# A change to a kernel

A Trainium2 kernel in raw Bass. Each change is traced through the code before it is run; then its result is given, and at the end why.

## The inputs

The reference program's inputs, by name, type and shape:

~~~text
L0_attn_hidden_states: float32 [2, 4096, 512]
L0_attn_Wq: float32 [512, 512]
L0_attn_Wk: float32 [512, 512]
L0_attn_Wv: float32 [512, 512]
L0_attn_Wb: float32 [512, 4]
L0_attn_conv_q_w: float32 [512, 4]
L0_attn_conv_k_w: float32 [512, 4]
L0_attn_conv_v_w: float32 [512, 4]
L0_attn_ms_w3: float32 [512, 3]
L0_attn_ms_w15: float32 [512, 15]
L0_attn_ms_w31: float32 [512, 31]
L0_attn_kernel_mix_w: float32 [384, 128]
L0_attn_channel_mixer_w: float32 [512, 512]
L0_attn_fusion_w1: float32 [524, 1024]
L0_attn_fusion_b1: float32 [1024]
L0_attn_fusion_w2: float32 [1024, 12]
L0_attn_fusion_b2: float32 [12]
L0_attn_o_norm_w: float32 [128]
L0_attn_Wo: float32 [512, 512]
L0_ffn_W_r: float32 [512, 512]
L0_ffn_W_k: float32 [512, 512]
L0_ffn_W_v: float32 [512, 512]
L0_ffn_mu_r: float32 [512]
L0_ffn_mu_k: float32 [512]
~~~

## The kernel

This version passes the check below. Parts that the changes do not touch are left out, as marked.

~~~python
from contextlib import ExitStack
import concourse.bass as bass
from concourse import mybir
F32 = mybir.dt.float32
BF16 = mybir.dt.bfloat16
ALU = mybir.AluOpType
ACT = mybir.ActivationFunctionType
AX = mybir.AxisListType
P = 128
H = 4
D = H * P
NB = 2
W = NB * P
CB = D // P
HID = 2 * D
HB = HID // P
TAPS = (3, 15, 31)
SK = 4
SH = SK - 1
VH = max(TAPS) - 1
NF = 3 * H
PARTS = 3
NROW = PARTS * PARTS * NF
Q = 32
LEVELS = [1 << i for i in range(5)]
# ... lines 26 to 31 stand in the diff
C_PART = C_IDQ + Q
C_ONES = C_PART + PARTS
# ... lines 34 to 36 left out
N_CST = C_HALF + 2
class Signal:
    def __init__(self, sem, n):
        self.sem, self.n = sem, n
    def upto(self, s, i=None):
        return self.sem, s * self.n + (self.n if i is None else i + 1)
class Chain:
    def __init__(self, sem):
        self.sem, self.n = sem, 0
# ... lines 46 to 52 left out
def build(nc, x, out, w):
    NS = x.shape[1] // P
    with ExitStack() as ctx:
        def sb(name, *shape, dtype=F32):
            return ctx.enter_context(nc.sbuf_tensor(name, list(shape), dtype))
        def bank(name):
            return ctx.enter_context(nc.psum_tensor(name, [P, 512], F32))
        def signal(name, n=1):
            return Signal(ctx.enter_context(nc.semaphore(name)), n)
        def semaphore(name):
            return ctx.enter_context(nc.semaphore(name))
        wq, wk, wv = (sb(n, P, CB, D) for n in ("wq", "wk", "wv"))
        wr, wfk, wfv = (sb(n, P, CB, D) for n in ("wr", "wfk", "wfv"))
        cm, wo = sb("cm", P, CB, D), sb("wo", P, CB, D)
        w1 = sb("w1", P, CB, HID)
        w1x = sb("w1x", NROW, HID, dtype=BF16)
        km = sb("km", P, 3, P)
        w2 = sb("w2", P, HB, Q)
        b1 = sb("b1", P, HB)
        b2 = sb("b2", P, NF)
        wb = sb("wb", P, CB, Q)
        onw = sb("onw", P, 1)
        mu = sb("mu", P, 2, CB)
        cw = sb("cw", P, 3, CB, SK)
        mw = sb("mw", P, sum(TAPS) * CB)
        cst = sb("cst", P, N_CST)
# ... lines 79 to 93 left out
        def ones_of(i):
            one = cst[:, C_IDQ:C_IDQ + Q].rearrange("p (n k) -> p n k", k=2)[:, :, i]
            return one[:, None, :].broadcast_to([P, NB * H, Q // 2])
# ... lines 97 to 112 stand in the diff
        S = sb("S", P, NB, D)
        dl = sb("dl", P, NB, D)
        my = [sb(f"my{i}", P, 3, W) for i in range(2)]
        ym = sb("ym", P, CB, W)
        ms = sb("ms", P, NB, D)
# ... lines 118 to 122 left out
        bqT, lgT = sb("bqT", P, W), sb("lgT", P, W)
        bt, gt, g = sb("bt", P, NB, H), sb("gt", P, NB, H), sb("g", P, NB, H)
        ft, ftT = sb("ft", P, NB, NF), sb("ftT", NROW, W, dtype=BF16)
        fparts, frest = sb("fparts", P, NB, PARTS, PARTS, NF, dtype=BF16), sb("frest", P, NB, NF)
# ... lines 127 to 133 stand in the diff
        dense = [bank(f"dense{i}") for i in range(2)]
        cell = [bank(f"cell{b}") for b in range(NB)]
# ... lines 136 to 146 left out
        def bank_heads(t):
            return t[:, :].rearrange("p (h d) -> p h d", h=H)
        def by_batch(t):
            return t.rearrange("p (b t) -> p b t", b=NB)
        def rows(r):
# ... lines 152 to 154 left out
        def hs(h):
            return slice(h * P, (h + 1) * P)
        def part(i):
            return fparts[:, :, :, i, :]
        def over(t):
            return t[:, :, None, :].broadcast_to([P, NB, PARTS, NF])
        def quarter(t, r, o=0):
# ... lines 162 to 170 stand in the diff
        projected, raw_done = signal("projected", 6), signal("raw_done", 6)
        raw_halo, v_halo = signal("raw_halo", 6), signal("v_halo")
        first_tap, convolved, silu_done = signal("first_tap", 6), signal("convolved", 12), signal("silu_done", 6)
        q_squared, bq_mm, bq_copied, bq_turned, bq_done = (
            signal("q_squared"), signal("bq_mm"), signal("bq_copied"), signal("bq_turned"), signal("bq_done"))
        tok_turned, tok_copied, tok_done = (
# ... lines 177 to 186 left out
        X_done, Wh_mm, Wh_done, Xh_mm, X_full = (
# ... lines 188 to 193 left out
        kTu_mm, S_done = signal("kTu_mm", NB), signal("S_done", NB)
        shifted = signal("shifted")
        x_diff, mixed_in = signal("x_diff"), signal("mixed_in", 2 * CB)
        key_mm, key_relu, key_done = signal("key_mm", 2), signal("key_relu", 2), signal("key_done", 2)
        gate_mm, gate_tanh, value_mm, gated, residual = (
            signal("gate_mm", NB), signal("gate_tanh", NB), signal("value_mm", NB), signal("gated", NB),
            signal("residual", NB))
        tap_zero, taps_done = signal("tap_zero", H), signal("taps_done", 3 * H)
# ... lines 202 to 209 left out
        v_part, ms_part, d_part = signal("v_part", NB), signal("ms_part", NB), signal("d_part", NB)
        o_two, o_all, o_sq, o_mean, o_inv, o_normed = (
            signal(n, NB) for n in ("o_two", "o_all", "o_sq", "o_mean", "o_inv", "o_normed"))
        oT_mm, oT_done, att_mm, xb_done = (
# ... lines 214 to 284 stand in the diff
                e.wait_ge(*x_var.upto(s))
# ... lines 286 to 288 left out
            def norms_q(s):
                e.wait_ge(*bq_done.upto(s))
                e.tensor_scalar(q2[:, :, :], bq[:, :, H:2 * H], 1.0, 1e-6, ALU.mult, ALU.add).then_inc(q2_done.sem, 1)
# ... lines 292 to 300 left out
            def invert_o(s, b):
                e.wait_ge(*o_sq.upto(s, b))
                e.tensor_scalar(oe[:, b, :], so[:, b, :], 1.0 / P, 1e-5, ALU.mult, ALU.add).then_inc(o_mean.sem, 1)
                e.wait_ge(*o_mean.upto(s, b))
                if s:
                    e.wait_ge(*o_normed.upto(s - 1, b))
# ... lines 307 to 318 stand in the diff
                    deviation(i)
# ... lines 320 to 325 left out
                if k:
# ... lines 327 to 333 stand in the diff
                    e.wait_ge(*bq_done.upto(s - 1))
                elif s:
                    e.wait_ge(*raw_done.upto(s - 1, 5))
                for c in range(CB):
# ... lines 338 to 343 stand in the diff
                if pair >= 2:
                    e.wait_ge(*raw_done.upto(s, pair - 2))
                for c in range(2):
                    for k in range(CB):
# ... lines 348 to 350 left out
            def beta_and_q_norm(s):
# ... lines 352 to 358 left out
                i.then_inc(bq_mm.sem, 1)
# ... lines 360 to 364 left out
            def turn_tokens(s, n):
                j, b = divmod(n, NB)
                e.wait_ge(*silu_done.upto(s, 3 + 2 * j))
                if n:
                    e.wait_ge(*tok_done.upto(s, n - 1))
# ... lines 370 to 376 stand in the diff
                e.wait_ge(*silu_done.upto(s, 3))
# ... lines 378 to 463 left out
            def state(s, b):
                e.wait_ge(*o_done.upto(s, b))
                for h in range(H):
# ... lines 467 to 472 stand in the diff
                for c in range(2):
                    for k in range(CB):
                        i = e.matmul(dense[pair][:, c * W:(c + 1) * W], wfk[:, k, hs(2 * pair + c)], xk[:, k, :],
# ... lines 476 to 481 stand in the diff
                    e.wait_ge(*gated.upto(s, 0))
                for k in range(CB):
                    i = e.matmul(dense[0][:, :], xr[:, k, hs(b)], wr[:, k, :], start=(k == 0), stop=(k == CB - 1))
                i.then_inc(gate_mm.sem, 1)
                e.wait_ge(*key_done.upto(s))
                for k in range(CB):
# ... lines 488 to 493 stand in the diff
                elif s:
                    e.wait_ge(*l_bias.upto(s - 1))
                for p in range(3):
# ... lines 497 to 513 stand in the diff
                    e.wait_ge(*hid_done.upto(s, pair - 2))
                for c in range(2):
                    o = dense[pair % 2][:, c * W:(c + 1) * W]
                    for k in range(CB):
                        e.matmul(by_batch(o), w1[:, k, hs(2 * pair + c)], xsh[s % 2][:, k, :, 1:1 + P], start=(k == 0),
                                 stop=False)
                    e.wait_ge(*f_done.upto(s))
# ... lines 521 to 526 stand in the diff
                    i = e.matmul(s_lgT[j * Q:(j + 1) * Q, :], w2[:, m, :], hd[m], start=(half == 0), stop=(half == 1))
# ... lines 528 to 533 left out
            def turn_o(s, b):
                e.wait_ge(*o_normed.upto(s, b))
                e.wait_ge(*hid_done.upto(s, HB // 2 - 2 + b))
                for h in range(H):
# ... lines 538 to 552 stand in the diff
                if k:
# ... lines 554 to 638 left out
                if k:
                    inverse_W(i - 1, 5)
                    inverse_Z(i - 1, 5)
# ... lines 642 to 648 stand in the diff
                             scale=rstd[:, b:b + 1]).then_inc(x_normed.sem, 1)
            def copy_xnT(s, b):
                e.wait_ge(*x_turned.upto(s, b))
                if s >= 2:
                    e.wait_ge(*hid_mm.upto(s - 2))
                    e.wait_ge(*mixed_in.upto(s - 2))
                    e.wait_ge(*bq_mm.upto(s - 2))
                e.copy(xsh[s % 2][:, :, b, 1:1 + P], bank_heads(front[b])).then_inc(xnT_done.sem, 1)
            def shift(s):
# ... lines 658 to 662 left out
                e.copy(xsh[s % 2][:, :, :, 0:1], xsh[1 - s % 2][:, :, :, P:P + 1]).then_inc(shifted.sem, 1)
            def take_raw_halo(s, pair):
# ... lines 665 to 669 left out
                e.copy(r[:, :, :, 0:SH], r[:, :, :, P:P + SH]).then_inc(raw_halo.sem, 1)
            def copy_raw(s, pair):
# ... lines 672 to 674 left out
                for c in range(2):
                    i = e.copy(raw[pair][:, c, :, SH:SH + P], by_batch(front[pair % 2][:, c * W:(c + 1) * W]))
                i.then_inc(raw_done.sem, 1)
# ... lines 678 to 690 stand in the diff
                    e.wait_ge(*o_mm.upto(s - 1))
                    e.wait_ge(*qk_mm.upto(s - 1))
                    e.wait_ge(*q_squared.upto(s - 1))
# ... lines 694 to 712 stand in the diff
                j, b = divmod(n, NB)
                tok = (ktok, vtok)[j]
                e.wait_ge(*tok_turned.upto(s, n))
                if s:
                    e.wait_ge(*(kTu_mm, v_part)[j].upto(s - 1, b))
                e.copy(tok[:, b, :], turn[:, :]).then_inc(tok_copied.sem, 1)
# ... lines 719 to 727 left out
                i.then_inc(tok_done.sem, 1)
            def copy_beta(s):
                e.wait_ge(*bq_mm.upto(s))
                if s:
                    e.wait_ge(*bq_turned.upto(s - 1))
                e.copy(bqT[:, :], s_bqT).then_inc(bq_copied.sem, 1)
            def tanh_beta(s):
# ... lines 735 to 737 left out
                e.copy(bq[:, :, :], s_bq.rearrange("p (b n) -> p b n", b=NB)).then_inc(bq_done.sem, 1)
# ... lines 739 to 741 left out
                e.activation(bt[:, :, :], bq[:, :, 0:H], ACT.Tanh, scale=0.5).then_inc(beta_tanh.sem, 1)
            def odd_ones(s):
# ... lines 744 to 747 left out
                e.copy(each_head(Yq).rearrange("p j (n k) -> p j n k", k=2)[:, :, :, 1], ones_of(1)).then_inc(ones_in.sem, 1)
# ... lines 749 to 756 stand in the diff
            def scale_v(s, b):
                e.wait_ge(*tok_done.upto(s, NB + b))
# ... lines 759 to 775 left out
            def copy_W(s):
                e.wait_ge(*W_mm.upto(s))
                e.wait_ge(*Z_mm.upto(s, NL - 2))
                e.activation(Wq[:, :, :, :].rearrange("p b h q -> p (b h q)"), inv[:, 0:W], ACT.Copy,
                             scale=-1.0).then_inc(Wo_done.sem, 1)
            def join_X(s):
# ... lines 782 to 788 left out
                e.copy(each_head(YW)[rows(1), :, 0:Q], z[rows(1), :, :]).then_inc(X_done.sem, 1)
            def copy_half_W(s):
                e.wait_ge(*Wh_mm.upto(s))
                if s:
                    e.wait_ge(*Xh_mm.upto(s - 1))
                e.activation(each_head(YW)[HP:P, :, :], inv[HP:P, :].rearrange("p (j q) -> p j q", q=HP), ACT.Copy,
                             scale=-1.0).then_inc(Wh_done.sem, 1)
            def join_half_X(s):
                e.wait_ge(*Xh_mm.upto(s))
                e.copy(X[0:HP, :, :].rearrange("p b (h d) -> p (b h) d", h=H)[:, :, HP:P],
# ... lines 799 to 804 stand in the diff
                for h in range(H):
# ... lines 806 to 811 stand in the diff
                    e.wait_ge(*o_normed.upto(s - 1, b))
                    e.wait_ge(*f_rest.upto(s - 1))
                for h in range(H):
                    i = e.activation(dl[:, b, hs(h)], cell[b][:, hs(h)], ACT.Copy, scale=rq[:, b, h:h + 1])
# ... lines 816 to 821 left out
            def relu_key(s, pair):
                e.wait_ge(*key_mm.upto(s, pair))
                e.wait_ge(*mixed_in.upto(s))
                e.activation(ka[:, 2 * pair:2 * pair + 2, :], dense[pair][:, :].rearrange("p (c w) -> p c w", c=2),
                             ACT.Relu).then_inc(key_relu.sem, 1)
# ... lines 827 to 833 stand in the diff
                    e.wait_ge(*residual.upto(s, 0))
                elif s:
# ... lines 836 to 850 stand in the diff
                e.wait_ge(*mix_mm.upto(s, h))
                if s and h == 0:
# ... lines 853 to 861 stand in the diff
                for h in range(H):
                    i = e.activation(dense[b][:, hs(h)], dense[b][:, hs(h)], ACT.Abs, accum_out=ft[:, b, h:h + 1])
                i.then_inc(ms_done.sem, 1)
            def feature_high(s):
                e.wait_ge(*ms_done.upto(s))
                e.wait_ge(*o_done.upto(s))
                e.wait_ge(*tok_done.upto(s))
                if s:
                    e.wait_ge(*f_turned.upto(s - 1))
                e.copy(part(0), over(ft)).then_inc(f_high.sem, 1)
            def feature_mid(s):
# ... lines 873 to 875 left out
                e.copy(part(1), over(frest)).then_inc(f_mid.sem, 1)
            def copy_features(s):
                e.wait_ge(*f_turned.upto(s))
                if s:
                    e.wait_ge(*hid_mm.upto(s - 1))
# ... lines 881 to 886 stand in the diff
                for c in range(2):
                    m = 2 * pair + c
                    i = e.activation(hd[m], dense[pair % 2][:, c * W:(c + 1) * W], ACT.Gelu, bias=b1[:, m:m + 1])
                i.then_inc(hid_done.sem, 1)
            def copy_logits(s):
# ... lines 892 to 894 left out
                e.copy(lgT[:, :], s_lgT).then_inc(lgT_done.sem, 1)
# ... lines 896 to 898 left out
            def weigh_v(s, b):
                e.wait_ge(*gates.upto(s))
                e.wait_ge(*tok_done.upto(s, NB + b))
# ... lines 902 to 924 left out
            def normalize_o(s, b):
                e.wait_ge(*o_inv.upto(s, b))
                for h in range(H):
                    i = e.activation(dl[:, b, hs(h)], dl[:, b, hs(h)], ACT.Copy, scale=rro[:, b, h:h + 1])
# ... lines 929 to 942 stand in the diff
                    scale_v(i - 2, 1)
# ... lines 944 to 1065 left out
                    copy_oT(i - 2, 1)
                if f:
# ... lines 1068 to 1074 stand in the diff
                    nonlocal done
# ... lines 1076 to 1094 stand in the diff
                e.wait_ge(xa_in, s * 16 + 16)
                for b in range(NB):
# ... lines 1097 to 1102 left out
            def mean_shift(s):
                e.wait_ge(*x_rstd.upto(s))
# ... lines 1105 to 1116 stand in the diff
                                                   ALU.add)
                        if t < SK - 1:
# ... lines 1119 to 1121 left out
            def beta_half(s):
                e.wait_ge(*beta_tanh.upto(s))
                e.tensor_scalar(gt[:, :, :], bt[:, :, :], 0.5, 0.5, ALU.mult, ALU.add).then_inc(beta_done.sem, 1)
            def norms_two(s):
                e.wait_ge(*tok_done.upto(s, NB - 1))
                if s:
                    e.wait_ge(*norms.upto(s - 1))
                e.tensor_scalar(k2[:, :, :], nk[:, :, :], 1e-6, None, ALU.add).then_inc(k2_done.sem, 1)
# ... lines 1130 to 1132 left out
            def gains(s):
# ... lines 1134 to 1139 left out
                e.tensor_tensor(g[:, :, :], gt[:, :, :], rk[:, :, :], ALU.mult).then_inc(gain.sem, 1)
            def make_aT(s, b):
# ... lines 1142 to 1144 left out
                e.tensor_tensor(heads(aT, b), bank_heads(cell[b]), mask(C_UPI), ALU.mult).then_inc(aT_done.sem, 1)
# ... lines 1146 to 1155 left out
            def mask_W(s, l):
# ... lines 1157 to 1160 left out
                src = inv[:, 0:P].rearrange("p (j n k) -> p j n k", j=NB * H, k=k)
                e.tensor_tensor(w_view(k), src, level_mask(l), ALU.mult).then_inc(W_done.sem, 1)
            def step_Y(s, l):
                k = LEVELS[l]
                yv = evens(Yq[:, :, :, :], k)
                if l == 0:
                    e.wait_ge(*W_done.upto(s, 0))
                    e.wait_ge(*ones_in.upto(s))
                    e.tensor_tensor(yv, ones_of(0)[:, :, :, None], w_view(k), ALU.subtract).then_inc(Y_done.sem, 1)
                else:
                    e.wait_ge(*Z_mm.upto(s, l - 1))
                    src = inv[:, W:W + P].rearrange("p (j n k) -> p j n k", j=NB * H, k=k)
                    e.tensor_tensor(yv, yv, src, ALU.subtract).then_inc(Y_done.sem, 1)
            def subtract_state(s, b):
                e.wait_ge(*kS_mm[b].upto(s))
                e.wait_ge(*v_scaled[b].upto(s))
                e.tensor_tensor(y[:, b, :], y[:, b, :], cell[b][:, :], ALU.subtract).then_inc(y_done[b].sem, 1)
            def add_state(s, b):
# ... lines 1179 to 1184 stand in the diff
                    e.wait_ge(*key_mm.upto(s - 1))
                    e.wait_ge(*gate_mm.upto(s - 1))
# ... lines 1187 to 1189 left out
                e.tensor_tensor(dx, xs[:, :, :, 1:1 + P], xs[:, :, :, 0:P], ALU.subtract).then_inc(x_diff.sem, 1)
                e.wait_ge(*x_diff.upto(s))
                for j, dst in enumerate((xr, xk)):
                    for c in range(CB):
                        e.scalar_tensor_tensor(by_batch(dst[:, c, :]), dx[:, c, :, :], mu[:, j, c:c + 1],
                                               xs[:, c, :, 0:P], ALU.mult, ALU.add).then_inc(mixed_in.sem, 1)
            def gate_value(s, b):
                e.wait_ge(*gate_tanh.upto(s, b))
                e.wait_ge(*value_mm.upto(s, b))
                e.scalar_tensor_tensor(th[:, :], th[:, :], 1.0, dense[1][:, :], ALU.add,
# ... lines 1200 to 1205 stand in the diff
                    else:
# ... lines 1207 to 1213 stand in the diff
                        i.then_inc(taps_done.sem, 1)
            def feature_rest(s):
# ... lines 1216 to 1218 left out
                e.tensor_tensor(frest[:, :, :], ft[:, :, :], fparts[:, :, 0, 0, :], ALU.subtract).then_inc(f_rest.sem, 1)
            def feature_low(s):
                e.wait_ge(*f_mid.upto(s))
                if s:
                    e.wait_ge(*f_turned.upto(s - 1))
# ... lines 1224 to 1229 stand in the diff
                e.tensor_tensor(lg[:, :, :, :].rearrange("p b h r -> p b (h r)"),
                                s_lg.rearrange("p (b n) -> p b n", b=NB),
                                b2[:, None, :].broadcast_to([P, NB, NF]), ALU.add).then_inc(l_bias.sem, 1)
                e.wait_ge(*l_bias.upto(s))
                e.tensor_reduce(mx[:, :], l3, AX.X, ALU.max).then_inc(l_max.sem, 1)
                e.wait_ge(*l_max.upto(s))
                e.tensor_tensor(l3, l3, mx[:, :, None].broadcast_to([P, NB * H, 3]), ALU.subtract).then_inc(l_sub.sem, 1)
            def softmax_rest(s):
                e.wait_ge(*l_exp.upto(s))
                e.tensor_reduce(sm[:, :], l3, AX.X, ALU.add).then_inc(l_sum.sem, 1)
# ... lines 1240 to 1246 left out
                e.tensor_tensor(gw[:, :, :, :].rearrange("p b h r -> p (b h) r"), l3,
                                rs[:, :, None].broadcast_to([P, NB * H, 3]), ALU.mult).then_inc(gates.sem, 1)
            def add_two(s, b):
                e.wait_ge(*d_part.upto(s, b))
                e.wait_ge(*ms_part.upto(s, b))
                e.tensor_tensor(dl[:, b, :], dl[:, b, :], ms[:, b, :], ALU.add).then_inc(o_two.sem, 1)
            def add_three(s, b):
                e.wait_ge(*o_two.upto(s, b))
                e.wait_ge(*v_part.upto(s, b))
                e.tensor_tensor(dl[:, b, :], dl[:, b, :], y[:, b, :], ALU.add).then_inc(o_all.sem, 1)
# ... lines 1257 to 1267 stand in the diff
                    taps(i - 2, 3, 44, 46)
                    taps(i - 2, 3, 47, 48)
# ... lines 1270 to 1509 left out
                if k:
                    taps(i - 1, 2, 15, 16)
                    taps(i - 1, 3, 38, 39)
# ... lines 1513 to 1520 stand in the diff
        def _(e):
# ... lines 1522 to 1534 left out
def kernel(**inputs):
# ... lines 1536 to 1538 left out
    cst = np.zeros((P, N_CST), np.float32)
# ... lines 1540 to 1578 left out
~~~

## The check

Each version is built for the chip and then run in the instruction-level simulator with its race detector on. The run must end, and the outputs must be finite and agree with the reference within bounds. A version can fail by a data race, a semaphore race, a deadlock, NaN or inf, wrong values, a read of memory that it has not written, or a refusal by the build. The simulator fills memory that was never written with NaN and refuses most reads of bytes that still belong to an earlier tile.

## Change 1, to the kernel above

~~~diff
--- before.py
+++ after.py
@@ -26,6 +26,7 @@
 NL = len(LEVELS)
 WOFF = [0, TAPS[0] * CB, (TAPS[0] + TAPS[1]) * CB]
 HP = P // 2
+HALF_ROOT = 0.5 ** 0.5
 C_UPI, C_ID = range(2)
 C_LEV = 2 * P
 C_IDQ = C_LEV + NL * Q // 2
@@ -97,16 +98,16 @@
         def power(n, exponent):
             return cst[:, C_HALF + exponent:C_HALF + exponent + 1].broadcast_to([P, n])
         xa = sb("xa", P, NB, D)
-        xb = sb("xb", P, NB, D)
+        xb = [sb(f"xb{i}", P, NB, D) for i in range(2)]
         xsh = [sb(f"xsh{i}", P, CB, NB, 1 + P) for i in range(2)]
         xr, xk = sb("xr", P, CB, W), sb("xk", P, CB, W)
         ka = sb("ka", P, CB, W)
         th = sb("th", P, D)
         raw = [sb(f"raw{i}", P, 2, NB, SH + P) for i in range(6)]
         qT, kT = sb("qT", P, CB, W), sb("kT", P, CB, W)
-        vT = sb("vT", P, CB, NB, VH + P)
+        vT = [sb(f"vT{i}", P, CB, NB, VH + P) for i in range(2)]
         ktok, vtok = sb("ktok", P, NB, D), sb("vtok", P, NB, D)
-        y, u = sb("y", P, NB, D), sb("u", P, NB, D)
+        y = sb("y", P, NB, D)
         Bm, X, aT = (sb(n, P, NB, D) for n in ("Bm", "X", "aT"))
         Yq, Xq, Wq = (sb(n, P, NB, H, Q) for n in ("Yq", "Xq", "Wq"))
         YW = sb("YW", P, NB, H, HP)
@@ -127,7 +128,7 @@
         lg, gw = sb("lg", P, NB, H, 3), sb("gw", P, NB, H, 3)
         mx, sm, rs = sb("mx", P, NB * H), sb("sm", P, NB * H), sb("rs", P, NB * H)
         so, oe, rro = sb("so", P, NB, H), sb("oe", P, NB, H), sb("rro", P, NB, H)
-        oT = sb("oT", P, CB, W)
+        u = Bm
         sq = u[:, :, :].rearrange("p b (c w) -> p (b c) w", w=W)
         hd = [t[:, c, :] for t in (xr, xk) for c in range(CB)]
         front = [bank(f"front{i}") for i in range(2)]
@@ -162,9 +163,12 @@
             return t.rearrange("p b (h d) -> p (b h) d", h=H)[rows(r), :, (r + o) * Q:(r + o + 1) * Q]
         def each_head(t):
             return t.rearrange("p b h q -> p (b h) q")
-        front_loaded, loaded = semaphore("front_loaded"), semaphore("loaded")
+        cst_in, q_in, k_in, v_in = (semaphore(n) for n in ("cst_in", "q_in", "k_in", "v_in"))
+        conv_in, mix_w_in, ffn_in, cm_in, fusion_in, split_in = (
+            semaphore(n) for n in ("conv_in", "mix_w_in", "ffn_in", "cm_in", "fusion_in", "split_in"))
         zeroed, scaled = semaphore("zeroed"), semaphore("weights_scaled")
-        xa_in, xb_in, stored = semaphore("xa_in"), semaphore("xb_in"), semaphore("stored")
+        xa_in, stored = semaphore("xa_in"), semaphore("stored")
+        xb_in = [semaphore(f"xb_in{i}") for i in range(2)]
         x_stats, x_mean, x_var, x_rstd, x_shift = (
             signal("x_stats", NB), signal("x_mean", NB), signal("x_var"), signal("x_rstd"), signal("x_shift"))
         x_normed, x_turned, xnT_done = signal("x_normed", NB), signal("x_turned", NB), signal("xnT_done", NB)
@@ -214,71 +218,70 @@
             signal("oT_mm", NB), signal("oT_done", NB), signal("att_mm", NB), signal("xb_done", NB))
         chain = Chain(semaphore("tap_chain"))
         def sync_program(e):
-            front_loads = [
-                (cst[:, :], w["cst"]),
-                (wq[:, :, :], w["wq"].rearrange("(k p) n -> p k n", p=P)),
-                (wk[:, :, :], w["wk"].rearrange("(k p) n -> p k n", p=P)),
-            ]
-            for j, n in enumerate(("cq", "ck", "cv")):
-                front_loads.append((cw[:, j, :, :], w[n].rearrange("(c p) k -> p c k", p=P)))
-            front_loads += [
-                (wv[:, :, :], w["wv"].rearrange("(k p) n -> p k n", p=P)),
-                (wb[:, :, 0:H], w["wb"].rearrange("(k p) n -> p k n", p=P)),
-            ]
-            assert len(front_loads) == N_FRONT
-            loads = [
-                (wr[:, :, :], w["wrT"].rearrange("(k p) n -> p k n", p=P)),
-                (wfk[:, :, :], w["wfkT"].rearrange("(k p) n -> p k n", p=P)),
-                (wfv[:, :, :], w["wfvT"].rearrange("(k p) n -> p k n", p=P)),
-                (cm[:, :, :], w["cm"].rearrange("(k p) n -> p k n", p=P)),
-                (wo[:, :, :], w["wo"].rearrange("(k p) n -> p k n", p=P)),
-                (w1[:, :, :], w["w1"][0:D, :].rearrange("(k p) n -> p k n", p=P)),
-                (km[:, :, :], w["km"].rearrange("(k p) n -> p k n", p=P)),
-                (w2[:, :, 0:NF], w["w2"].rearrange("(k p) n -> p k n", p=P)),
-                (b1[:, :], w["b1"]),
-                (b2[:, :], w["b2"][None, :].broadcast_to([P, NF])),
-                (onw[:, :], w["onw"].rearrange("(p a) -> p a", a=1)),
-                (mu[:, 0, :], w["mu_r"]),
-                (mu[:, 1, :], w["mu_k"]),
-            ]
-            for j, t in enumerate(TAPS):
-                loads.append((mw[:, WOFF[j]:WOFF[j] + CB * t].rearrange("p (c k) -> p c k", k=t),
-                              w[f"m{t}"].rearrange("(c p) k -> p c k", p=P)))
-            rows = xr[:, :, :].rearrange("p c w -> p (c w)")
-            for i in range(PARTS * PARTS):
-                loads.append((rows[i * NF:(i + 1) * NF, :], w["w1"][D:D + NF, :]))
-            assert len(loads) == N_LOADS
+            def load(signal, dst, src):
+                e.dma_start(dst, src).then_inc(signal, 16)
+            def by_rows(t):
+                return t.rearrange("(k p) n -> p k n", p=P)
+            def load_projections():
+                load(q_in, wq[:, :, :], by_rows(w["wq"]))
+                for j, n in enumerate(("cq", "ck", "cv")):
+                    load(q_in, cw[:, j, :, :], w[n].rearrange("(c p) k -> p c k", p=P))
+                load(k_in, wk[:, :, :], by_rows(w["wk"]))
+                load(v_in, wv[:, :, :], by_rows(w["wv"]))
+                e.wait_ge(zeroed, N_ZEROED)
+                load(v_in, wb[:, :, 0:H], by_rows(w["wb"]))
+            def load_convolutions():
+                for j, t in enumerate(TAPS):
+                    load(conv_in, mw[:, WOFF[j]:WOFF[j] + CB * t].rearrange("p (c k) -> p c k", k=t),
+                         w[f"m{t}"].rearrange("(c p) k -> p c k", p=P))
+                load(conv_in, mu[:, 0, :], w["mu_r"])
+                load(conv_in, mu[:, 1, :], w["mu_k"])
+                load(mix_w_in, km[:, :, :], by_rows(w["km"]))
+            def load_rest():
+                load(ffn_in, wfk[:, :, :], by_rows(w["wfkT"]))
+                load(ffn_in, wr[:, :, :], by_rows(w["wrT"]))
+                load(ffn_in, wfv[:, :, :], by_rows(w["wfvT"]))
+                load(cm_in, cm[:, :, :], by_rows(w["cm"]))
+                load(fusion_in, w1[:, :, :], by_rows(w["w1"][0:D, :]))
+                load(fusion_in, w2[:, :, 0:NF], by_rows(w["w2"]))
+                load(fusion_in, b1[:, :], w["b1"])
+                load(fusion_in, b2[:, :], w["b2"][None, :].broadcast_to([P, NF]))
+                load(split_in, wo[:, :, :], by_rows(w["wo"]))
+                load(split_in, onw[:, :], w["onw"].rearrange("(p a) -> p a", a=1))
+                whole = ms[:, :, :].rearrange("p b d -> p (b d)")
+                for i in range(PARTS * PARTS):
+                    load(split_in, whole[i * NF:(i + 1) * NF, :], w["w1"][D:D + NF, :])
             def load_x(s):
                 if s:
                     e.wait_ge(*x_turned.upto(s - 1))
                 e.dma_start(xa[:, :, :], x[:, s * P:(s + 1) * P, :].rearrange("b p d -> p b d")).then_inc(xa_in, 16)
             def load_residual(s):
-                if s:
-                    e.wait_ge(stored, s * 16)
-                e.dma_start(xb[:, :, :], x[:, s * P:(s + 1) * P, :].rearrange("b p d -> p b d")).then_inc(xb_in, 16)
+                if s >= 2:
+                    e.wait_ge(stored, (s - 1) * 16)
+                e.dma_start(xb[s % 2][:, :, :], x[:, s * P:(s + 1) * P, :].rearrange("b p d -> p b d")).then_inc(xb_in[s % 2], 16)
             def store(s):
                 e.wait_ge(*xb_done.upto(s))
-                e.dma_start(out[:, s * P:(s + 1) * P, :].rearrange("b p d -> p b d"), xb[:, :, :]).then_inc(stored, 16)
-            e.wait_ge(zeroed, N_ZEROED)
-            for dst, src in front_loads:
-                e.dma_start(dst, src).then_inc(front_loaded, 16)
+                e.dma_start(out[:, s * P:(s + 1) * P, :].rearrange("b p d -> p b d"), xb[s % 2][:, :, :]).then_inc(stored, 16)
+            load(cst_in, cst[:, :], w["cst"])
+            load_x(0)
+            load_projections()
+            load_convolutions()
+            load_x(1)
+            load_rest()
             for i in range(NS + 2):
-                if i == 1:
-                    for dst, src in loads:
-                        e.dma_start(dst, src).then_inc(loaded, 16)
-                if i < NS:
+                if 2 <= i < NS:
                     load_x(i)
+                if 1 <= i <= NS:
+                    load_residual(i - 1)
                 if i >= 2:
                     store(i - 2)
-                if 1 <= i <= NS:
-                    load_residual(i - 1)
             e.wait_ge(stored, 16 * NS)
         def pool_program(e):
-            for t in (wb[:, :, :], w2[:, :, :], S[:, :, :], vT[:, :, :, :], X[:, :, :], YW[:, :, :, :], xsh[0][:, :, :, :],
-                      *(r[:, :, :, :] for r in raw)):
+            for t in (wb[:, :, :], w2[:, :, :], xsh[0][:, :, :, 0:1], *(r[:, :, :, 0:SH] for r in raw), vT[0][:, :, :, 0:VH],
+                      S[:, :, :], X[:, :, :], YW[:, :, :, :]):
                 e.memset(t, 0.0).then_inc(zeroed, 1)
             e.wait_ge(zeroed, N_ZEROED)
-            e.wait_ge(front_loaded, 16 * N_FRONT)
+            e.wait_ge(cst_in, 16)
             def deviation(s):
                 e.wait_ge(*x_mean.upto(s))
                 e.tensor_scalar(vare[:, :], mv[:, :, 1], 1.0, 1e-5, ALU.mult, ALU.add).then_inc(x_var.sem, 1)
@@ -307,12 +310,10 @@
                 e.tensor_tensor(rro[:, b, :], oe[:, b, :], power(H, 1), ALU.pow).then_inc(o_inv.sem, 1)
             def add_residual(s, b):
                 e.wait_ge(*gated.upto(s, b))
-                e.wait_ge(xb_in, s * 16 + 16)
-                e.tensor_tensor(xb[:, b, :], xb[:, b, :], th[:, :], ALU.add).then_inc(residual.sem, 1)
+                e.wait_ge(xb_in[s % 2], s // 2 * 16 + 16)
+                e.tensor_tensor(xb[s % 2][:, b, :], xb[s % 2][:, b, :], th[:, :], ALU.add).then_inc(residual.sem, 1)
             for i in range(NS + 2):
                 f, k, c = i < NS, 1 <= i <= NS, i >= 2
-                if i == 1:
-                    e.wait_ge(loaded, 16 * N_LOADS)
                 if k:
                     norms_k(i - 1)
                 if f:
@@ -327,7 +328,7 @@
                     add_residual(i - 1, 0)
         def tensor_program(e):
             e.wait_ge(zeroed, N_ZEROED)
-            e.wait_ge(front_loaded, 16 * N_FRONT)
+            e.wait_ge(cst_in, 16)
             def turn_x(s, b):
                 e.wait_ge(*x_normed.upto(s, b))
                 if s and b == 0:
@@ -338,6 +339,8 @@
                     i = e.transpose(front[b][:, hs(c)], xa[:, b, hs(c)], ident)
                 i.then_inc(x_turned.sem, 1)
             def project(s, pair):
+                if s == 0 and pair % 2 == 0:
+                    e.wait_ge(*((q_in, 64), (k_in, 16), (v_in, 32))[pair // 2])
                 wt, c0 = (wq, wk, wv)[pair // 2], 2 * (pair % 2)
                 if pair == 0:
                     e.wait_ge(*xnT_done.upto(s))
@@ -370,7 +373,7 @@
                 elif s:
                     e.wait_ge(*tok_done.upto(s - 1))
                 for h in range(H):
-                    t = kT[:, h, hs(b)] if j == 0 else vT[:, h, b, VH:VH + P]
+                    t = kT[:, h, hs(b)] if j == 0 else vT[s % 2][:, h, b, VH:VH + P]
                     i = e.transpose(turn[:, hs(h)], t, ident)
                 i.then_inc(tok_turned.sem, 1)
             def gram(s, b):
@@ -467,6 +470,8 @@
                     i = e.matmul(cell[b][:, hs(h)], ktok[:, b, hs(h)], u[:, b, hs(h)], start=True, stop=True)
                 i.then_inc(kTu_mm.sem, 1)
             def ffn_key(s, pair):
+                if s == 0:
+                    e.wait_ge(ffn_in, 48)
                 e.wait_ge(*mixed_in.upto(s))
                 if s:
                     e.wait_ge(*xb_done.upto(s - 1, pair))
@@ -476,6 +481,8 @@
                                      start=(k == 0), stop=(k == CB - 1))
                 i.then_inc(key_mm.sem, 1)
             def ffn_out(s, b):
+                if s == 0:
+                    e.wait_ge(ffn_in, 48)
                 if b == 0:
                     e.wait_ge(*key_relu.upto(s, 0))
                 else:
@@ -488,6 +495,8 @@
                     i = e.matmul(dense[1][:, :], ka[:, k, hs(b)], wfv[:, k, :], start=(k == 0), stop=(k == CB - 1))
                 i.then_inc(value_mm.sem, 1)
             def kernel_mix(s, h):
+                if s == 0:
+                    e.wait_ge(mix_w_in, 16)
                 e.wait_ge(*taps_done.upto(s, 3 * h + 2))
                 if h:
                     e.wait_ge(*mix_done.upto(s, h - 1))
@@ -497,17 +506,24 @@
                     i = e.matmul(s_mix, km[:, p, :], my[h % 2][:, p, :], start=(p == 0), stop=(p == 2))
                 i.then_inc(mix_mm.sem, 1)
             def channel_mix(s, b):
+                if s == 0:
+                    e.wait_ge(cm_in, 16)
                 e.wait_ge(*mix_done.upto(s))
                 e.wait_ge(*(gate_tanh, gated)[b].upto(s))
                 for k in range(CB):
                     i = e.matmul(dense[b][:, :], ym[:, k, hs(b)], cm[:, k, :], start=(k == 0), stop=(k == CB - 1))
                 i.then_inc(ms_mm.sem, 1)
             def turn_features(s):
+                if s == 0:
+                    e.wait_ge(scaled, N_SCALED)
                 e.wait_ge(*f_low.upto(s))
                 for b in range(NB):
                     e.matmul(s_ft[:, hs(b)], fparts[:, b, :, :, :].rearrange("p j i n -> p (j i n)"), ident16[:, :],
                              start=True, stop=True).then_inc(f_turned.sem, 1)
             def hidden(s, pair):
+                if s == 0:
+                    e.wait_ge(fusion_in, 64)
+                    e.wait_ge(scaled, N_SCALED)
                 if pair < 2:
                     e.wait_ge(*ms_done.upto(s, pair))
                 else:
@@ -521,6 +537,8 @@
                     i = e.matmul(o, w1x[:, hs(2 * pair + c)], ftT[:, :], start=False, stop=True)
                 i.then_inc(hid_mm.sem, 1)
             def logits(s, half):
+                if s == 0:
+                    e.wait_ge(fusion_in, 64)
                 e.wait_ge(*hid_done.upto(s, 2 * half + 1))
                 for j in range(HB // 2):
                     m = half * (HB // 2) + j
@@ -538,15 +556,14 @@
                     i = e.transpose(dense[b][:, hs(h)], dl[:, b, hs(h)], ident)
                 i.then_inc(oT_mm.sem, 1)
             def attend(s, b):
+                if s == 0:
+                    e.wait_ge(scaled, N_SCALED)
                 e.wait_ge(*oT_done.upto(s, b))
                 for h in range(H):
-                    i = e.matmul(dense[b][:, :], oT[:, h, hs(b)], wo[:, h, :], start=(h == 0), stop=(h == H - 1))
+                    i = e.matmul(dense[b][:, :], ms[:, b, hs(h)], wo[:, h, :], start=(h == 0), stop=(h == H - 1))
                 i.then_inc(att_mm.sem, 1)
             for i in range(NS + 2):
                 f, k, c = i < NS, 1 <= i <= NS, i >= 2
-                if i == 1:
-                    e.wait_ge(loaded, 16 * N_LOADS)
-                    e.wait_ge(scaled, N_SCALED)
                 if c:
                     half_W(i - 2)
                     half_X(i - 2)
@@ -642,7 +659,7 @@
                     ffn_key(i - 1, 0)
         def scalar_program(e):
             e.wait_ge(zeroed, N_ZEROED)
-            e.wait_ge(front_loaded, 16 * N_FRONT)
+            e.wait_ge(cst_in, 16)
             def normalize(s, b):
                 e.wait_ge(*x_shift.upto(s))
                 e.activation(xa[:, b, :], xa[:, b, :], ACT.Identity, bias=nmr[:, b:b + 1],
@@ -678,13 +695,16 @@
             def take_v_halo(s):
                 if s == 0:
                     return
-                e.wait_ge(*taps_done.upto(s - 1))
-                e.wait_ge(*tok_done.upto(s - 1))
-                e.copy(vT[:, :, :, 0:VH], vT[:, :, :, P:P + VH]).then_inc(v_halo.sem, 1)
-            def short_dst(pair, c):
+                e.wait_ge(*silu_done.upto(s - 1))
+                if s >= 2:
+                    e.wait_ge(*taps_done.upto(s - 2))
+                e.copy(vT[s % 2][:, :, :, 0:VH], vT[1 - s % 2][:, :, :, P:P + VH]).then_inc(v_halo.sem, 1)
+            def short_dst(s, pair, c):
                 j, c0 = pair // 2, 2 * (pair % 2)
-                return vT[:, c0 + c, :, VH:VH + P] if j == 2 else by_batch((qT, kT)[j][:, c0 + c, :])
+                return vT[s % 2][:, c0 + c, :, VH:VH + P] if j == 2 else by_batch((qT, kT)[j][:, c0 + c, :])
             def short_first(s, pair):
+                if s == 0:
+                    e.wait_ge(q_in, 64)
                 j, c0, r = pair // 2, 2 * (pair % 2), raw[pair]
                 e.wait_ge(*raw_done.upto(s, pair))
                 if s and pair == 0:
@@ -694,19 +714,22 @@
                 if s and pair == 2:
                     e.wait_ge(*kTu_mm.upto(s - 1))
                     e.wait_ge(*tok_done.upto(s - 1))
-                if s and pair == 4:
-                    e.wait_ge(*v_halo.upto(s - 1))
+                if s >= 2 and pair == 4:
+                    e.wait_ge(*taps_done.upto(s - 2))
+                    e.wait_ge(*tok_done.upto(s - 2))
+                    e.wait_ge(*v_halo.upto(s - 2))
                 for c in range(2):
-                    i = e.activation(short_dst(pair, c), r[:, c, :, 0:P], ACT.Copy, scale=cw[:, j, c0 + c, 0:1])
+                    i = e.activation(short_dst(s, pair, c), r[:, c, :, 0:P], ACT.Copy, scale=cw[:, j, c0 + c, 0:1])
                 i.then_inc(first_tap.sem, 1)
             def short_silu(s, pair):
                 e.wait_ge(*convolved.upto(s, 2 * pair + 1))
                 for c in range(2):
-                    i = e.activation(short_dst(pair, c), short_dst(pair, c), ACT.Silu)
+                    i = e.activation(short_dst(s, pair, c), short_dst(s, pair, c), ACT.Silu)
                 i.then_inc(silu_done.sem, 1)
             def square_q(s):
                 e.wait_ge(*silu_done.upto(s, 1))
                 if s:
+                    e.wait_ge(*Wh_mm.upto(s - 1))
                     e.wait_ge(*kTu_mm.upto(s - 1))
                 e.activation(sq, qT[:, :, :], ACT.Square).then_inc(q_squared.sem, 1)
             def copy_tokens(s, n):
@@ -749,8 +772,9 @@
             def scale_B(s, b):
                 e.wait_ge(*gram_mm.upto(s, b))
                 e.wait_ge(*gain.upto(s))
-                if s:
-                    e.wait_ge(*Wh_mm.upto(s - 1))
+                e.wait_ge(*bq_mm.upto(s))
+                if s:
+                    e.wait_ge(*kTu_mm.upto(s - 1))
                 for h in range(H):
                     i = e.activation(Bm[:, b, hs(h)], cell[b][:, hs(h)], ACT.Copy, scale=g[:, b, h:h + 1])
                 i.then_inc(B_done.sem, 1)
@@ -799,6 +823,7 @@
                        inv[0:HP, :].rearrange("p (j q) -> p j q", q=HP)).then_inc(X_full.sem, 1)
             def copy_u(s, b):
                 e.wait_ge(*all_mm[b].upto(s))
+                e.wait_ge(*Wh_mm.upto(s))
                 e.wait_ge(*gain.upto(s))
                 if s:
                     e.wait_ge(*kTu_mm.upto(s - 1, b))
@@ -806,6 +831,8 @@
                     i = e.activation(u[:, b, hs(h)], cell[b][:, hs(h)], ACT.Copy, scale=g[:, b, h:h + 1])
                 i.then_inc(u_done[b].sem, 1)
             def copy_o(s, b):
+                if s == 0:
+                    e.wait_ge(scaled, N_SCALED)
                 e.wait_ge(*o_mm.upto(s, b))
                 e.wait_ge(*rq_done.upto(s))
                 if s:
@@ -827,7 +854,7 @@
             def square_key(s, pair):
                 e.wait_ge(*key_relu.upto(s, pair))
                 k = ka[:, 2 * pair:2 * pair + 2, :]
-                e.activation(k, k, ACT.Square).then_inc(key_done.sem, 1)
+                e.activation(k, k, ACT.Square, scale=HALF_ROOT).then_inc(key_done.sem, 1)
             def tanh_gate(s, b):
                 e.wait_ge(*gate_mm.upto(s, b))
                 if b:
@@ -836,15 +863,19 @@
                     e.wait_ge(*residual.upto(s - 1, 1))
                 e.activation(th[:, :], dense[0][:, :], ACT.Tanh, scale=0.5).then_inc(gate_tanh.sem, 1)
             def first_taps(s, h):
+                if s == 0:
+                    e.wait_ge(conv_in, 80)
                 if h == 0:
                     e.wait_ge(*silu_done.upto(s))
+                    if s:
+                        e.wait_ge(*v_halo.upto(s - 1))
                 if h >= 2:
                     e.wait_ge(*mix_mm.upto(s, h - 2))
                 elif s:
                     e.wait_ge(*mix_mm.upto(s - 1, h + 2))
                 for p in range(3):
                     j, c = (3 * h + p) // CB, (3 * h + p) % CB
-                    i = e.activation(by_batch(my[h % 2][:, p, :]), vT[:, c, :, VH - TAPS[j] + 1:VH - TAPS[j] + 1 + P],
+                    i = e.activation(by_batch(my[h % 2][:, p, :]), vT[s % 2][:, c, :, VH - TAPS[j] + 1:VH - TAPS[j] + 1 + P],
                                      ACT.Copy, scale=mw[:, WOFF[j] + c * TAPS[j]:WOFF[j] + c * TAPS[j] + 1])
                 i.then_inc(tap_zero.sem, 1)
             def copy_mix(s, h):
@@ -853,9 +884,11 @@
                     e.wait_ge(*ms_mm.upto(s - 1))
                 e.copy(ym[:, h, :], s_mix).then_inc(mix_done.sem, 1)
             def copy_ms(s, b):
+                if s == 0:
+                    e.wait_ge(scaled, N_SCALED)
                 e.wait_ge(*ms_mm.upto(s, b))
                 if s:
-                    e.wait_ge(*o_two.upto(s - 1, b))
+                    e.wait_ge(*att_mm.upto(s - 1, b))
                     e.wait_ge(*f_rest.upto(s - 1))
                 e.copy(ms[:, b, :], dense[b][:, :]).then_inc(ms_copied.sem, 1)
                 e.wait_ge(*ms_copied.upto(s, b))
@@ -881,6 +914,8 @@
                 for b in range(NB):
                     e.activation(ftT[:, hs(b)], s_ft[:, hs(b)], ACT.Copy, scale=1.0 / P).then_inc(f_done.sem, 1)
             def gelu_hidden(s, pair):
+                if s == 0:
+                    e.wait_ge(fusion_in, 64)
                 e.wait_ge(*hid_mm.upto(s, pair))
                 e.wait_ge(*gate_mm.upto(s))
                 e.wait_ge(*key_mm.upto(s))
@@ -929,14 +964,10 @@
                 i.then_inc(o_normed.sem, 1)
             def copy_oT(s, b):
                 e.wait_ge(*oT_mm.upto(s, b))
-                if s:
-                    e.wait_ge(*att_mm.upto(s - 1))
-                e.copy(oT[:, :, hs(b)], bank_heads(dense[b])).then_inc(oT_done.sem, 1)
+                e.wait_ge(*o_two.upto(s, b))
+                e.copy(ms[:, b, :], dense[b][:, :]).then_inc(oT_done.sem, 1)
             for i in range(NS + 2):
                 f, k, c = i < NS, 1 <= i <= NS, i >= 2
-                if i == 1:
-                    e.wait_ge(loaded, 16 * N_LOADS)
-                    e.wait_ge(scaled, N_SCALED)
                 if c:
                     copy_W(i - 2)
                     spread_X(i - 2)
@@ -1068,7 +1099,7 @@
                     copy_raw(i, 1)
         def vector_program(e):
             e.wait_ge(zeroed, N_ZEROED)
-            e.wait_ge(front_loaded, 16 * N_FRONT)
+            e.wait_ge(cst_in, 16)
             def prepare_weights():
                 done = 0
                 def then(ins):
@@ -1076,19 +1107,19 @@
                     done += 1
                     ins.then_inc(scaled, 1)
                     e.wait_ge(scaled, done)
-                then(e.tensor_scalar(wfv[:, :, :], wfv[:, :, :], 0.5, None, ALU.mult))
+                e.wait_ge(split_in, 16 * (2 + PARTS * PARTS))
                 for k in range(CB):
                     then(e.tensor_scalar(wo[:, k, :], wo[:, k, :], onw[:, 0:1], None, ALU.mult))
                 then(e.tensor_copy(ident16[:, :], ident))
-                whole, rest, chosen = (t[0:NROW, :, :].rearrange("p c w -> p (c w)") for t in (xr, xk, ka))
+                whole, chosen = (t[0:NROW, :, :].rearrange("p b d -> p (b d)") for t in (ms, dl))
                 for j in range(PARTS):
                     pick = cst[0:NROW, C_PART + j:C_PART + j + 1]
-                    then(e.tensor_copy(w1x[:, :], (rest if j else whole)))
+                    then(e.tensor_copy(w1x[:, :], whole))
                     if j == 0:
                         then(e.tensor_scalar(chosen, w1x[:, :], pick, None, ALU.mult))
                     else:
                         then(e.scalar_tensor_tensor(chosen, w1x[:, :], pick, chosen, ALU.mult, ALU.add))
-                    then(e.tensor_tensor(rest, (rest if j else whole), w1x[:, :], ALU.subtract))
+                    then(e.tensor_tensor(whole, whole, w1x[:, :], ALU.subtract))
                 then(e.tensor_copy(w1x[:, :], chosen))
                 assert done == N_SCALED
             def statistics(s):
@@ -1105,12 +1136,14 @@
                 e.scalar_tensor_tensor(nmr[:, :], mv[:, :, 0], -1.0, rstd[:, :], ALU.mult,
                                        ALU.mult).then_inc(x_shift.sem, 1)
             def short_conv(s, pair):
+                if s == 0:
+                    e.wait_ge(q_in, 64)
                 j, c0, r = pair // 2, 2 * (pair % 2), raw[pair]
                 e.wait_ge(*first_tap.upto(s, pair))
                 last = {}
                 for t in range(1, SK):
                     for c in range(2):
-                        dst = vT[:, c0 + c, :, VH:VH + P] if j == 2 else by_batch((qT, kT)[j][:, c0 + c, :])
+                        dst = vT[s % 2][:, c0 + c, :, VH:VH + P] if j == 2 else by_batch((qT, kT)[j][:, c0 + c, :])
                         if t > 1:
                             e.wait_ge(*last[c])
                         i = e.scalar_tensor_tensor(dst, r[:, c, :, t:t + P], cw[:, j, c0 + c, t:t + 1], dst, ALU.mult,
@@ -1179,6 +1212,8 @@
                 e.wait_ge(*kTu_mm.upto(s, b))
                 e.tensor_tensor(S[:, b, :], S[:, b, :], cell[b][:, :], ALU.add).then_inc(S_done.sem, 1)
             def mix_in(s):
+                if s == 0:
+                    e.wait_ge(conv_in, 80)
                 e.wait_ge(*xnT_done.upto(s))
                 if s:
                     e.wait_ge(*shifted.upto(s - 1))
@@ -1200,6 +1235,8 @@
                                        ALU.mult).then_inc(gated.sem, 1)
             last_tap = {}
             def taps(s, h, lo, hi):
+                if s == 0:
+                    e.wait_ge(conv_in, 80)
                 for t, p, j, c in plans[h][lo:hi]:
                     if t == 1:
                         e.wait_ge(*tap_zero.upto(s, h))
@@ -1207,7 +1244,7 @@
                         e.wait_ge(*last_tap[h, p])
                     o = by_batch(my[h % 2][:, p, :])
                     off, col = VH - (TAPS[j] - 1) + t, WOFF[j] + c * TAPS[j] + t
-                    i = e.scalar_tensor_tensor(o, vT[:, c, :, off:off + P], mw[:, col:col + 1], o, ALU.mult, ALU.add)
+                    i = e.scalar_tensor_tensor(o, vT[s % 2][:, c, :, off:off + P], mw[:, col:col + 1], o, ALU.mult, ALU.add)
                     if t < TAPS[j] - 1:
                         last_tap[h, p] = chain.link(i)
                     else:
@@ -1224,6 +1261,8 @@
                 e.tensor_tensor(part(2), over(frest), part(1), ALU.subtract).then_inc(f_low.sem, 1)
             l3 = lg[:, :, :, :].rearrange("p b h r -> p (b h) r")
             def softmax_top(s):
+                if s == 0:
+                    e.wait_ge(fusion_in, 64)
                 e.wait_ge(*logits_mm.upto(s))
                 if s:
                     e.wait_ge(*gates.upto(s - 1))
@@ -1257,11 +1296,10 @@
             def add_attention(s, b):
                 e.wait_ge(*att_mm.upto(s, b))
                 e.wait_ge(*residual.upto(s, b))
-                e.tensor_tensor(xb[:, b, :], xb[:, b, :], dense[b][:, :], ALU.add).then_inc(xb_done.sem, 1)
+                e.tensor_tensor(xb[s % 2][:, b, :], xb[s % 2][:, b, :], dense[b][:, :], ALU.add).then_inc(xb_done.sem, 1)
             for i in range(NS + 2):
                 f, k, c = i < NS, 1 <= i <= NS, i >= 2
-                if i == 1:
-                    e.wait_ge(loaded, 16 * N_LOADS)
+                if i == 2:
                     prepare_weights()
                 if c:
                     taps(i - 2, 2, 44, 45)
@@ -1513,8 +1551,8 @@
                     taps(i - 1, 3, 42, 43)
                     taps(i - 1, 2, 19, 20)
                     taps(i - 1, 3, 41, 42)
-        N_FRONT, N_LOADS, N_ZEROED = 8, 25, 13
-        N_SCALED = 2 + CB + 3 * PARTS + 1
+        N_ZEROED = 13
+        N_SCALED = CB + 1 + 3 * PARTS + 1
         plans = [tap_plan(h) for h in range(H)]
         block = ctx.enter_context(nc.Block())
         @block.sync
~~~

### Trace

1. Hunks in order.
   - Constants: `HALF_ROOT`.
   - Tiles: `xb` and `vT` become two slots, `u = Bm`, `oT` goes.
   - Semaphores: `front_loaded`/`loaded` are split into ten, and `xb_in` into two.
   - Sync: the loads are regrouped, the `w1` tail rows land in `ms`, and `load_residual` precedes `store`.
   - Pool: narrower memsets (`xsh[0]`, `raw`, `vT[0]` halos only); `add_residual` by slot.
   - Tensor: first-chunk waits in `project`, `ffn_*`, `kernel_mix`, `channel_mix`, `turn_features`, `hidden`, `logits`, `attend`; `attend` reads `ms`.
   - Scalar: `take_v_halo`, `short_dst`, `short_first`, `square_q`, `scale_B`, `copy_u`, `copy_o`, `square_key`, `first_taps`, `copy_ms`, `copy_oT`.
   - Vector: `prepare_weights` moves to i == 2 and uses `ms`, `dl`; `vT` and `xb` go by slot.
   - Counts: `N_SCALED = CB + 1 + 3 * PARTS + 1`.

2. Load counts.
   - `q_in`: wq plus three cw, 4 × 16 = 64. `k_in` 16. `v_in`: wv, wb = 32.
   - `conv_in`: three mw, two mu = 80. `mix_w_in` 16, `ffn_in` 48, `cm_in` 16.
   - `fusion_in`: w1, w2, b1, b2 = 64. `split_in`: 2 + 9 = 11, so 176.
   - Every wait asks for the group's full total, so the Trainium skill's DMA warning, that an intermediate value does not tell which bytes landed, does not apply.
   - `scaled`: 4 + 1 + 9 + 1 = 15, matching the assert.
   - Memsets: wb, w2, xsh, six raw, vT, S, X, YW = 13.

3. Does each first reader wait for its weight?
   - `cw`: `short_first` and `short_conv` wait q_in. `mw`, `mu`: `first_taps`, `taps`, `mix_in` wait conv_in.
   - `b2`: `softmax_top`. `b1`: `gelu_hidden`. `w2`: `logits`. `ident16`, `w1x`, `wo`: scaled.
   - `wb` is covered only by `project(0, 4)`. The q norm's call site is left out, but it needs `square_q`. `turn_x` waits `bq_done.upto(s - 1)` for `front[0]`, which points to the q-norm product following the projections in that bank. No printed line puts it earlier.
   - The DMAs into `wb` and `w2` follow `e.wait_ge(zeroed, N_ZEROED)`, so they cannot race the memsets.

4. Are the narrower memsets enough?
   - `xsh[0]` column 0 is zero, and its other columns come from `copy_xnT`. `xsh[1]` column 0 comes from `shift`.
   - `raw` columns 3 on come from `copy_raw`.
   - `vT[0]` columns 0 to 29 are zero and 30 to 157 come from the convolution. `vT[1]` columns 0 to 29 come from `take_v_halo(1)`, reading `vT[0]` 128 to 157 after `silu_done.upto(0)`. No unwritten column is read.

5. Slots of `vT`, with the skipped `take_v_halo(0)` in the count.
   - `v_halo.upto(s - 1)` asks for s, reached by halo copy s, so `first_taps(1, 0)` waits for halo copy 1.
   - `short_first(2, 4)` rewrites slot 0. It waits `taps_done.upto(0)`, `tok_done.upto(0)`, and `v_halo.upto(0)`, which is halo copy 1, another reader of slot 0's tail.
   - Halo copy 2 writes slot 0's head after `taps_done.upto(0)`. Pair 5 follows pair 4's waits on the same queue.
   - `taps`, `turn_tokens`, `short_conv` and `first_taps` all index `s % 2`.
   - The waits dropped from `take_v_halo` covered one buffer. kT keeps `tok_done.upto(s - 1)`, and `my` keeps its `mix_mm` waits.

6. Bm, u and sq share 4,096 bytes.
   - Chunk s writes sq, then Bm, then u.
   - `square_q(s)` waits `Wh_mm.upto(s - 1)` and `kTu_mm.upto(s - 1)`. `scale_B(s)` waits `bq_mm.upto(s)` and `kTu_mm.upto(s - 1)`. `copy_u(s, b)` waits `Wh_mm.upto(s)`.
   - Is Wh the last reader of Bm? The removed guard in `scale_B` was exactly `Wh_mm.upto(s - 1)`, consistent with that; the matmul lines are left out.
   - Can these waits cycle? `half_W(i - 2)` opens the tensor iteration, and the old `square_q` already waited for kTu of s - 1. `gain` descends from bq through `beta_tanh`, so the bq_mm wait adds no new dependency direction.

7. `ms` as oT.
   - `copy_oT` writes `ms[:, b, :]` after `o_two.upto(s, b)`, add_two's read.
   - `attend` reads `ms[:, b, hs(h)]`, a 128 × 128 block for head h and batch b, the block that `oT[:, h, hs(b)]` held.
   - `copy_ms(s)` waits `att_mm.upto(s - 1, b)`. Write-after-read is covered in both directions.

8. `prepare_weights` at i == 2.
   - 108 rows of `ms`, 2 × 512 = 1024 = HID columns, match the DMA rows and `w1x`.
   - The in-place residue gives the same three bf16 parts as before. `chosen` is first written at j == 0.
   - `copy_ms` and `copy_o` wait `scaled` for chunk 0 before overwriting `ms` and `dl`.
   - Could iteration 1 of Vector depend on such a wait? `copy_o` follows `half_X(i - 2)`, and `copy_ms` follows taps that include `taps(i - 2, 3, 47, 48)`; both belong to i == 2, after the preparation has started. The loads need only x_turned(0) before them.

9. `xb` slots and sync order.
   - `load_residual(2)` waits stored 16, which is store 0; only store 0 has then been issued, so the count is unambiguous. `load_residual(3)` waits 32.
   - Reader values: s = 0 and 1 wait 16, s = 2 and 3 wait 32, on separate semaphores.
   - `th` and the dense banks keep `residual` and `xb_done` waits, so dropping the store ordering frees nothing shared. `load_residual` moving ahead of `store` only relaxes the queue.

10. Values: `Square` with scale √0.5 gives 0.5·k², replacing the halved `wfv`. The rounding change is tiny, and the scale is a legal immediate.

11. Space, as bytes per partition.
    - Weights: eight × 8192, w1 16384, w1x 2048, km 1536, w2 1024, smalls about 1600, cst about 1500: about 89,600.
    - xa 4096, xb 8192, xsh 8256, xr/xk/ka 12288, th 2048, raw 12576, qT/kT 8192, vT 10112, ktok/vtok 8192, y 4096, Bm/X/aT 12288: subtotal about 180,000.
    - Small squares 5120, S/dl 8192, my 6144, ym and ms 8192, bqT/lgT 2048: about 209,700. Printed small tiles add about 1,600, for about 211,300.
    - The Trainium skill gives about 208 KiB, or 212,992. The change adds 4096 + 5056 and removes 8192, a net 960 bytes.
    - Lines 118 to 122, the rest of cst and any padding are left out, so the margin cannot be closed. The printed sum does fit.

12. Weighing. No unordered access, short count or wait cycle appears. The riskiest new access is `copy_u` into Bm, closed by `e.wait_ge(*Wh_mm.upto(s))`. The tight space total is the main remaining doubt, ahead of unseen call order. The forecast is a pass.

Verdict before the run: it passes the check (chance of passing: 72 in 100).

### Result

The version passed the check.

## Why change 1 passed

A near version failed with a semaphore race:

~~~text
SemaphoreRace: Pool (I-310) waits for semaphore $113 xb_in >= 16, which can be met by SP (I-89) (incremented it to 16) and also by SP (I-92) (incremented it to 32): on hardware the wait may pass after either.
~~~

From that version to this one:

~~~diff
--- before.py
+++ after.py
@@ -168,5 +168,6 @@
             semaphore(n) for n in ("conv_in", "mix_w_in", "ffn_in", "cm_in", "fusion_in", "split_in"))
         zeroed, scaled = semaphore("zeroed"), semaphore("weights_scaled")
-        xa_in, xb_in, stored = semaphore("xa_in"), semaphore("xb_in"), semaphore("stored")
+        xa_in, stored = semaphore("xa_in"), semaphore("stored")
+        xb_in = [semaphore(f"xb_in{i}") for i in range(2)]
         x_stats, x_mean, x_var, x_rstd, x_shift = (
             signal("x_stats", NB), signal("x_mean", NB), signal("x_var"), signal("x_rstd"), signal("x_shift"))
@@ -258,5 +259,5 @@
                 if s >= 2:
                     e.wait_ge(stored, (s - 1) * 16)
-                e.dma_start(xb[s % 2][:, :, :], x[:, s * P:(s + 1) * P, :].rearrange("b p d -> p b d")).then_inc(xb_in, 16)
+                e.dma_start(xb[s % 2][:, :, :], x[:, s * P:(s + 1) * P, :].rearrange("b p d -> p b d")).then_inc(xb_in[s % 2], 16)
             def store(s):
                 e.wait_ge(*xb_done.upto(s))
@@ -310,5 +311,5 @@
             def add_residual(s, b):
                 e.wait_ge(*gated.upto(s, b))
-                e.wait_ge(xb_in, s * 16 + 16)
+                e.wait_ge(xb_in[s % 2], s // 2 * 16 + 16)
                 e.tensor_tensor(xb[s % 2][:, b, :], xb[s % 2][:, b, :], th[:, :], ALU.add).then_inc(residual.sem, 1)
             for i in range(NS + 2):
~~~

Most exposed was the residual load, now double-buffered. `load_residual` waits only `if s >= 2`, and `load_residual(i - 1)` now stands ahead of `store(i - 2)`, whose `xb_done` wait used to come between, so SP issues loads 0 and 1 with no wait between them that follows Pool's wait for load 0 or load 0's own increment. The near version gave both `xb_in`: I-89 raised it to 16, I-92 to 32, and Pool's I-310 wait for 16 could be met by either. Those ids are likely the loads of chunks 0 and 1 and the wait in `add_residual(0, 0)`; the message names engines, not functions. The rule comes from the message. The Trainium skill's DMA page agrees: with two DMAs in flight on one semaphore, the later one's early engine increments can fill the count before the earlier data has landed.

Here `.then_inc(xb_in[s % 2], 16)` separates neighbouring loads, and `s // 2 * 16 + 16` gives 16 for chunks 0 and 1, 32 for 2 and 3. Reuse is ordered too: load 2 waits `stored` 16, store 0 waits `e.wait_ge(*xb_done.upto(s))`, and `add_attention` increments that only after `residual.upto(s, b)`, hence after chunk 0's wait. So one load per semaphore is outstanding. The old kernel was protected by one buffer: `if s: e.wait_ge(stored, s * 16)` kept load 1 behind store 0.

On a chip. No chip run of this version is shown, and a pass in the simulator leaves that open.

The trace in hindsight. Step 9 decided the case: recounted, load 2 waits `stored` 16, load 3 waits 32, and the readers wait 16, 16, 32, 32 "on separate semaphores". It saw that the move ahead of `store` relaxes the queue, but did not ask whether loads 0 and 1 are then in flight together, nor follow `xb_done` and `residual` back to the reader's wait, so the real risk is closed only in part; step 12 put the riskiest access at `copy_u`. The pass settles step 11's doubt, that the tiles fit, and for the simulator step 6's question about the last reader of `Bm` and step 8's about a cycle. Step 3's place for the q norm, step 6's reading of Wh and the left-out part of step 11's sum rested on lines not printed.

To carry over. When a DMA destination becomes two slots and the issuer's wait moves back one chunk, count the loads that can then be in flight on one semaphore. Give each slot its own, and trace its next increment back to the previous reader's wait or to the increments that wait counted.
